# A change to a kernel

A Trainium2 kernel in raw Bass. Each change is traced through the code before it is run; then its result is given, and at the end why.

## The inputs

The reference program's inputs, by name, type and shape:

~~~text
x: float32 [4, 128, 512]
ctx_1024: float32 [4, 2048, 512]
_lenS2: int32 [4]
L0_xattn_Wq: float32 [512, 1024]
L0_xattn_Wk: float32 [512, 1024]
L0_xattn_Wv: float32 [512, 1024]
L0_xattn_Wo: float32 [1024, 512]
L0_xattn_q_norm_w: float32 [64]
L0_xattn_k_norm_w: float32 [64]
L0_attn_w_qkv: float32 [512, 3, 16, 64]
L0_attn_b_qkv: float32 [3, 16, 64]
L0_attn_w_out: float32 [16, 64, 512]
L0_attn_b_out: float32 [512]
L0_ffn_w_gate: float32 [1536, 512]
L0_ffn_w_up: float32 [1536, 512]
L0_ffn_w_down: float32 [512, 1536]
~~~

## The kernel

This version passes the check below. Parts that the changes do not touch are left out, as marked.

~~~python
from contextlib import ExitStack
import concourse.bass as bass
from concourse import mybir
F32 = mybir.dt.float32
F32R = mybir.dt.float32r
F16 = mybir.dt.float16
BF16 = mybir.dt.bfloat16
I32 = mybir.dt.int32
ALU = mybir.AluOpType
ACT = mybir.ActivationFunctionType
AX_X = mybir.AxisListType.X
ABSMAX = bass.bass_isa.ReduceOp.absmax
P = 128
B = 4
D = 512
KD = D // P
S = 2048
HEADS, HD = 16, 64
E = HEADS * HD
# ... lines 20 to 25 left out
GROUPS = HEADS // 2
# ... lines 27 to 29 left out
CTX_RAWS, KTS, VS, PROBS, PTS, QS = 4, 6, 11, 6, 3, 3
PIECES = 3 * 12
WGROUP = 4
# ... lines 33 to 38 left out
MIN_SCALE = 1e-12
ROUND = 1.5 * 2.0 ** 23
VW = HD + 1
FF = 1536
KF = FF // P
# ... lines 44 to 47 left out
C_UP, W_UP = 256.0, 8192.0
CW = 1.0 / (C_UP * W_UP)
Q_UP, K_UP, V_UP, P_UP = 32.0, 1024.0, 16.0, 4096.0
# ... lines 51 to 56 left out
def wait(eng, semaphore, value):
    if not isinstance(value, int) or value > 0:
        eng.wait_ge(semaphore, value)
def program(nc, x, ctx_t, lens, wq, wk, wv, wo, q_norm, k_norm, w_qkv, b_qkv, w_out, b_out,
            w_gate, w_up, w_down, out):
    with ExitStack() as whole:
        of_stage = [None, []]
        def sb(name, shape, dt, ctx=whole):
            return ctx.enter_context(nc.sbuf_tensor(name, shape, dt))
        def sems(ctx, names):
            handles = [nc.alloc_semaphore(n) for n in names.split()]
            if ctx is not of_stage[0]:
                of_stage[:] = [ctx, []]
                def give_back(held=of_stage[1]):
                    nc.clear_and_free_semaphores(held)
                    nc.all_engine_barrier()
                ctx.callback(give_back)
            of_stage[1].extend(handles)
            return handles
        pair = [whole.enter_context(nc.psum_tensor(f"pair{i}", [P, 4, 256], F32)) for i in range(3)]
        bank = [pair[i // 2][:, 2 * (i % 2):2 * (i % 2) + 2, :].rearrange("p a n -> p (a n)") for i in range(6)]
        bank += [whole.enter_context(nc.psum_tensor(f"bank{i}", [P, 512], F32)) for i in (6, 7)]
        resid = sb("resid", [P, B, D], F32)
        q_kept = nc.dram_tensor("q_kept", [B, HALVES, P, 2, HH, P], F16, kind="Internal").ap()
        w_kept = nc.dram_tensor("w_kept", [PIECES, P, 2 * D], F16, kind="Internal").ap()
        ident = sb("ident", [P, P], F32)
        ident16 = sb("ident16", [P, P], F16)
        half_neg = sb("half_neg", [P, 64], F32)
        side_kept = nc.dram_tensor("side_kept", [SIDES, P, 2 * D], F16, kind="Internal").ap()
        x_tops, bqk = sb("x_tops", [P, B], F32), sb("bqk", [P, HEADS], F32)
        raws = sb("raws", [P, CTX_RAWS * D], F32)
# ... lines 88 to 96 left out
        wt = [w_qkv_at[:, j // 8, j // 2 % 4, j % 2 * E:(j % 2 + 1) * E] if j < 16 else w_qkv_at[:, (j - 16) // 4, j % 4, 2 * E:3 * E]
              for j in range(2 * KF)]
        wt = [t.rearrange("p (a i) -> p a i", i=P) for t in wt]
        side_in = sems(whole, " ".join(f"side_in{i}" for i in range(DRAINED // 4)))
        ot_in = sems(whole, "ot_in0 ot_in1")
        xt_in = sems(whole, " ".join(f"xt_in{i}" for i in range(B)))
        wt_in = sems(whole, " ".join(f"wt_in{i}" for i in range(PIECES // WGROUP)))
        with ExitStack() as attn:
            ot = sb("ot", [P, B, 2, GROUPS, P], F16, attn)
            o_parts = [sb(f"o_parts{i}", [P, 2, P], F16, attn) for i in range(2)]
            prologue(nc, sems, sb, bank, locals())
# ... lines 108 to 115 stand in the diff
        wq_hi, wq_lo = (sb(n, [P, KD, E], F32R, c) for n in ("wq_hi", "wq_lo"))
        raw = [sb(f"w_raw{i}", [P, E], F32, c) for i in range(RAWS)]
# ... lines 118 to 121 left out
        xn = sb("xn", [P, B, D], F32, c)
        xt_hi, xt_lo = (sb(n, [P, KD, B * P], F32R, c) for n in ("xt_hi", "xt_lo"))
# ... lines 124 to 128 left out
        q_n, q_w = ([xn[:, 2 * j + i, :].rearrange("p (h d) -> p h d", h=HH) for i in range(2)] for j in range(2))
# ... lines 130 to 132 left out
        w_in = sems(c, " ".join(f"w_in{i}" for i in range(RAWS)))
        consts, stat, agg, v_eps, rs, x_n, x_tr, x_hi, x_lo = sems(
            c, "consts stat agg v_eps rs x_n x_tr x_hi x_lo")
        wh_done, wl_done, wnorm = sems(c, "wh_done wl_done wnorm")
        qp_done, sq_done, raw_done, ss_done, ms_done, rinv_done, qn_done, qw_done = sems(
# ... lines 138 to 142 left out
        block = c.enter_context(nc.Block())
# ... lines 144 to 154 left out
        def _(sp):
            for b in range(B):
                sp.dma_start(resid[:, b, :], g["x"][b]).then_inc(x_in, 16)
            for i, n in enumerate(("q_norm", "k_norm")):
                sp.dma_start(qk_norm[:, i, :], g[n].partition_broadcast(P)).then_inc(norm_in, 16)
            for j in range(3 * KD):
                wait(sp, wl_done, j - RAWS + 1)
                sp.dma_start(raw[j % RAWS][:, :], g[("wq", "wk", "wv")[j // KD]].rearrange(
                    "(k p) n -> p k n", p=P)[:, j % KD, :]).then_inc(w_in[j % RAWS], 16)
            for m in range(UNITS):
                sp.wait_ge(st_a, m + 1)
                sp.wait_ge(st_b, m + 1)
                sp.dma_start(g["q_kept"][unit(m)[0], unit(m)[1]], q_st[m % 2][:, :, :, :]).then_inc(q_out[m % 2], 16)
            for i in range(2):
                sp.wait_ge(q_out[i], 16 * UNITS // 2)
        @block.gpsimd
        def _(pool):
            nc.gpsimd.memset(ident[:, :], 0.0).then_inc(consts, 1)
            nc.gpsimd.memset(ident16[:, :], 0.0).then_inc(consts, 1)
            nc.gpsimd.memset(half_neg[:, :], -0.5).then_inc(consts, 1)
            pool.wait_ge(consts, 3)
            for t in (ident, ident16):
                nc.gpsimd.affine_select(out=t[:, :], in_=t[:, :], compare_op=ALU.not_equal, fill=1.0, base=0,
                                        pattern=[[-1, P]], channel_multiplier=1).then_inc(consts, 1)
            pool.wait_ge(agg, B)
            nc.gpsimd.tensor_scalar(var_eps[:, :], mean_var[:, :, 1], LN_EPS, None, ALU.add).then_inc(v_eps, 1)
            pool.wait_ge(v_eps, 1)
            nc.gpsimd.tensor_tensor(rstd[:, :], var_eps[:, :], half_neg[:, 0:B], ALU.pow).then_inc(rs, 1)
            pool.wait_ge(wnorm, 1)
            for n in range(UNITS + 1):
                if n < UNITS:
                    pool.wait_ge(ss_done, n + 1)
                    nc.gpsimd.tensor_scalar(q_ms[:, n, :], q_ss[:, n, :], 1.0 / HD, RMS_EPS, ALU.mult,
                                            ALU.add).then_inc(ms_done, 1)
                    pool.wait_ge(ms_done, n + 1)
                    nc.gpsimd.tensor_tensor(q_rinv[:, n, :], q_ms[:, n, :], half_neg[:, 0:HH],
                                            ALU.pow).then_inc(rinv_done, 1)
                if n >= 1:
                    m = n - 1
                    pool.wait_ge(qn_done, m + 1)
                    wait(pool, lo_done, m - 1)
                    nc.gpsimd.tensor_tensor(q_w[m % 2][:, :, :], q_n[m % 2][:, :, :],
                                            norm_w[:, :].unsqueeze(1).to_broadcast([P, HH, HD]),
                                            ALU.mult).then_inc(qw_done, 1)
        @block.tensor
        def _(pe):
            pe.wait_ge(consts, 5)
            for b in range(B):
                pe.wait_ge(x_n, b + 1)
                for k in range(KD):
                    mm = nc.tensor.transpose(bank[b][:, k * P:(k + 1) * P], xn[:, b, k * P:(k + 1) * P], ident[:, :])
                mm.then_inc(x_tr, 1)
            for n in range(UNITS + 3):
                if n < UNITS:
                    b, half, _ = unit(n)
                    pe.wait_ge(x_lo, min(n + 1, B))
                    wait(pe, raw_done, n - 3)
                    project(nc, bank[n % 4][:, :], [xt_hi[:, k, b * P:(b + 1) * P] for k in range(KD)],
                            [xt_lo[:, k, b * P:(b + 1) * P] for k in range(KD)],
                            [wq_hi[:, k, half * 512:(half + 1) * 512] for k in range(KD)],
                            [wq_lo[:, k, half * 512:(half + 1) * 512] for k in range(KD)],
                            (lambda k: pe.wait_ge(wl_done, k + 1)) if n == 0 else None).then_inc(qp_done, 1)
                if n >= 3:
                    m = n - 3
                    pe.wait_ge(lo_done, m + 1)
                    pe.wait_ge(hi2_done, m + 1)
                    wait(pe, st_a, m)
                    for h in range(HH):
                        mm = nc.tensor.transpose(t_a[:, h * P:(h + 1) * P],
                                                 stack[m % 2][:, h, 0:2, :].rearrange("p a d -> p (a d)"), ident16[:, :])
                    mm.then_inc(tr_a, 1)
                    wait(pe, st_b, m)
                    for h in range(HH):
                        mm = nc.tensor.transpose(t_b[:, h * P:(h + 1) * P],
                                                 stack[m % 2][:, h, 1:3, :].rearrange("p a d -> p (a d)"), ident16[:, :])
                    mm.then_inc(tr_b, 1)
# ... lines 231 to 326 left out
def project(nc, to, x_hi, x_lo, w_hi, w_lo, between=None):
    n = len(x_hi)
    for k in range(n):
        if between:
            between(k)
        nc.tensor.matmul(to, x_hi[k], w_hi[k], start=(k == 0), stop=False)
        nc.tensor.matmul(to, x_hi[k], w_lo[k], start=False, stop=False)
        mm = nc.tensor.matmul(to, x_lo[k], w_hi[k], start=False, stop=(k == n - 1))
    return mm
def cross_attention(nc, sems, sb, bank, g):
    with ExitStack() as c:
        half_neg, wkv_hi, wkv_lo, ctx_raw, ctx_hi, ctx_lo = (
            g[n] for n in ("half_neg", "wkv_hi", "wkv_lo", "ctx_raw", "ctx_hi", "ctx_lo"))
        resid, ot, xt, wo_at, w_qkv_at, side_kept, side_in, ot_in, xt_in, o_parts, bqk = (
            g[n] for n in ("resid", "ot", "xt", "wo_at", "w_qkv_at", "side_kept", "side_in", "ot_in", "xt_in", "o_parts", "bqk"))
# ... lines 342 to 369 left out
        NB = D // BLOCK
# ... lines 371 to 375 left out
        w_up = [sb(f"w_up{i}", [P, NB], F32, c) for i in range(2)]
        xn = [w_raw[i][:, :, :].rearrange("p a i -> p (a i)") for i in range(2)]
        xn_parts = w_parts
        rec_done, oh_done, ol_done, op_done, r_done, stat, agg, v_eps, rs, xn_done, xh_done, xl_done = sems(
            c, "o_rec_done o_high_done o_low_done op_done r_done ln1_stat ln1_agg ln1_v_eps ln1_rs xn_done xh_done xl_done")
# ... lines 381 to 392 left out
        lens_in, ready, lens_done, left_done, mask_done = sems(c, "lens_in ready lens_done left_done mask_done")
# ... lines 394 to 397 left out
        pt_in = sems(c, " ".join(f"pt_in{i}" for i in range(PTS)))
# ... lines 399 to 404 left out
        turned = [bank[4 + i][:, :].bitcast(F16) for i in range(2)]
        block = c.enter_context(nc.Block())
# ... lines 407 to 436 left out
        def side_rows(j):
# ... lines 438 to 442 left out
            return g["w_qkv"][k * P:(k + 1) * P, n * D:(n + 1) * D]
        def side_home(j):
# ... lines 445 to 447 left out
            return w_qkv_at[:, :, k, n * D:(n + 1) * D]
        def weight(lag, slot):
            b, at = divmod(slot - lag, 2 * CHUNKS * GROUPS)
            j, at = divmod(at - 2 * W_FIRST, 2 * W_EVERY)
            return W_BATCH * b + j if at == 0 and 0 <= j < W_BATCH and 0 <= b < B else None
# ... lines 453 to 459 stand in the diff
            sp.dma_start(lens_i[:, :], g["lens"].partition_broadcast(P)).then_inc(lens_in, 16)
            def load(j):
# ... lines 462 to 466 left out
            for t in range(2):
                sp.dma_start(bqk[:, :].rearrange("p (i t) -> p i t", t=2)[:, :, t],
                             g["b_qkv"][t * E:(t + 1) * E].rearrange("(i p) -> p i", p=P),
                             allow_slow_non_contiguous=True).then_inc(bqk_in[0], 16)
            for slot in range(-1, LAST):
                if (n := part(EXP_LAG + 1, slot)) is not None and n < PE_TURNS:
# ... lines 473 to 510 left out
                if (u := whole_unit(4, slot)) is not None:
                    sp.wait_ge(ol_done, u + 1)
# ... lines 513 to 748 left out
        def _(pe):
            for slot in range(LAST):
                d = slot // 2
                if d < PROJS:
# ... lines 753 to 762 left out
                    mm.then_inc(proj_done, 1)
                if (n := part(PV_LAG, slot)) is not None:
# ... lines 765 to 773 left out
                    to = o_new[:, h, :]
                    for t in range(TILES):
# ... lines 776 to 778 left out
                        mm = nc.tensor.matmul(to, lo, v_hi[at % VS][:, t, h, :], start=False,
                                              stop=(k == CHUNKS - 1 and t == TILES - 1))
                    mm.then_inc(pv_done, 1)
                if (n := part(SCORE_LAG, slot)) is not None:
# ... lines 783 to 788 left out
                    for i in range(2):
                        mm = nc.tensor.matmul(scores[:, :], q_st[u % QS][:, i, h, :],
                                              kt[at % KTS][:, h, :], start=(i == 0), stop=(i == 1))
                    mm.then_inc(s_done, 1)
                if (n := part(EXP_LAG + 2, slot)) is not None and n >= PE_TURNS:
# ... lines 794 to 798 left out
                    for i in range(2 * TILES):
                        mm = nc.tensor.transpose(turned[n % 2][:, i * P:(i + 1) * P],
                                                 p_parts[n % PTS][:, i // TILES, i % TILES * P:(i % TILES + 1) * P], ident16[:, :])
                    mm.then_inc(pt_turned, 1)
                for b in range(2):
# ... lines 804 to 812 left out
                    for k in range(first, first + 2):
                        hi, lo = (ot[:, b, i, k, :] for i in range(2))
                        nc.tensor.matmul(bank[b][:, :], hi, wo_at[:, 0, k, :], start=(k == 0), stop=False)
                        nc.tensor.matmul(bank[b][:, :], hi, wo_at[:, 1, k, :], start=False, stop=False)
# ... lines 817 to 847 stand in the diff
        NORMS = [("out", 2), ("out", 3)] + [("again", b) for b in range(B)]
        RING = ([("qk", 0, i) for i in range(2)] + [("out", 2)] + [("qk", 0, i) for i in range(2, 7)] + [("out", 3)]
# ... lines 850 to 852 left out
        at = {key: n for n, key in enumerate(RING)}
        split_no = {key: sum(k[0] in ("qk", "v") for k in RING[:n + 1]) for n, key in enumerate(RING)}
        xn2 = raws[:, :].rearrange("p (b n) -> p b n", b=B)
        qk_hi, qk_lo = (sb(n, [P, HEADS, B * P], F16, c) for n in ("qk_hi", "qk_lo"))
        v_hi, v_lo = (sb(n, [P, B, HEADS, VW], F16, c) for n in ("att_v_hi", "att_v_lo"))
        probs = [sb(f"att_probs{i}", [P, 4, P], F32, c) for i in range(4)]
        p_parts = [sb(f"att_parts{i}", [P, 2, 4 * P], F16, c) for i in range(3)]
        pt = [sb(f"att_pt{i}", [P, 8, P], F16, c) for i in range(3)]
# ... lines 861 to 863 left out
        xn = [sb(f"att_xn{i}", [P, D], F32, c) for i in range(2)]
# ... lines 865 to 876 left out
        bv_in, b_out_in, bv_hi_done, bv_lo_done, ready, zeroed, b_added = sems(
            c, "bv_in b_out_in bv_hi_done bv_lo_done att_ready zeroed b_added")
        w_out_in = sems(c, "w_out_in0 w_out_in1")
        pt_in = sems(c, " ".join(f"att_pt_in{i}" for i in range(3)))
        ots_in = sems(c, "ots_in0 ots_in1")
        s_done, max_done, neg_done, exp_done, ph_done, pl_done, pv_done = sems(
            c, "att_s att_max_done att_neg att_exp att_ph att_pl att_pv")
        rec_done, o_done, oh_done, ol_done = sems(c, "att_rec_done att_o att_oh att_ol")
        stat, agg, v_eps, rs, xn_done, xh_done, xl_done, top_done = sems(
# ... lines 886 to 888 left out
        block = c.enter_context(nc.Block())
# ... lines 890 to 1001 left out
        def _(pe):
# ... lines 1003 to 1019 left out
            def values(b, n):
# ... lines 1021 to 1033 left out
                mm.then_inc(ring_done, 1)
            def out_projected(key, parts, weights):
                to = placed(key)
                for k in range(GROUPS):
# ... lines 1038 to 1040 left out
                    mm = nc.tensor.matmul(to[:, :], lo, weights[:, 0, k, :], start=False, stop=(k == GROUPS - 1))
                mm.then_inc(ring_done, 1)
# ... lines 1043 to 1052 left out
            def scored(b):
                pe.wait_ge(ring_free, at["qk", b // 2, 15] + 1)
                s = slice(b * P, (b + 1) * P)
                for i in range(GROUPS):
                    if i % 4 == 0:
                        for a in range(2):
                            j = 2 * (i // 4) + a
                            wait(pe, exp_done, 4 * (4 * (b - 1) + j + 1))
                            nc.tensor.matmul(score_bank(j)[:, :], less[:, :], beyond[:, :, :].rearrange("p h k -> p (h k)"),
                                             start=True, stop=False)
                    for q, k in ((qk_hi, qk_hi), (qk_hi, qk_lo), (qk_lo, qk_hi)):
                        for a in range(2):
                            rows = slice(HD * a, HD * (a + 1))
                            mm = nc.tensor.matmul(score_bank(2 * (i // 4) + a)[:, i % 4 * P:(i % 4 + 1) * P], q[rows, 2 * i, s],
                                                  k[rows, 2 * i + 1, s], start=False, stop=(i % 4 == 3 and q is qk_lo))
                    if i % 4 == 3:
                        mm.then_inc(s_done, 1)
            def valued(n):
# ... lines 1071 to 1075 left out
                for i in range(4):
                    h = 8 * (j // 2) + 2 * i + j % 2
                    hi, lo, to = pt[n % 3][:, i, :], pt[n % 3][:, 4 + i, :], pv[:, j % 2, i, :]
                    nc.tensor.matmul(to, hi, v_hi[:, b, h, :], start=True, stop=False)
# ... lines 1080 to 1085 stand in the diff
                if i == 7:
                    out(3)
                queries_keys(0, i)
# ... lines 1089 to 1092 left out
            for i in range(16):
                if i in (2, 5, 9, 12):
                    n = 2 * (2, 5, 9, 12).index(i)
# ... lines 1096 to 1108 left out
            valued(10)
            valued(11)
# ... lines 1111 to 1118 stand in the diff
                key, s = ("qk", half, i), slice(half * HALF, (half + 1) * HALF)
                act.wait_ge(ring_done, at[key] + 1)
                nc.scalar.activation(qk_hi[:, i, s], bank_of(key)[:, 0:HALF], ACT.Identity, bias=bqk[:, i:i + 1]).then_inc(ring_hi, 1)
            def high_v(b, n):
                key = ("v", b, n)
                act.wait_ge(ring_done, at[key] + 1)
                nc.scalar.activation(v_hi[:, b, 8 * n:8 * n + 8, 0:HD], bank_of(key)[:, :].rearrange("p (h e) -> p h e", h=8),
                                     ACT.Copy).then_inc(ring_hi, 1)
            def x_high(m):
                act.wait_ge(xn_done, m + 1)
                nc.scalar.activation(xn_parts[m][:, 0, :], xn[m][:, :], ACT.Copy).then_inc(xh_done, 1)
            def powers(n):
                act.wait_ge(neg_done, n + 1)
                wait(act, pl_done, n - 3)
                for i in range(4):
                    nc.scalar.activation(probs[n % 4][:, i, :], score_bank(n % 4)[:, i * P:(i + 1) * P], ACT.Exp, scale=SCALE,
                                         bias=neg_max[n % 2][:, i:i + 1]).then_inc(exp_done, 1)
                act.wait_ge(exp_done, 4 * (n + 1))
                wait(act, pt_in[n % 3], 16 * (n // 3))
                nc.scalar.activation(p_parts[n % 3][:, 0, :], probs[n % 4][:, :, :].rearrange("p h k -> p (h k)"),
                                     ACT.Copy).then_inc(ph_done, 1)
            def o_high(n):
                act.wait_ge(o_done, n + 1)
                wait(act, ots_in[n % 2], 16 * (n // 2))
                nc.scalar.activation(o_parts[n % 2][:, 0, :], o_n[n % 2][:, :, :].rearrange("p h e -> p (h e)"),
                                     ACT.Copy).then_inc(oh_done, 1)
            act.wait_ge(bv_in, 16)
            nc.scalar.activation(bv_hi[0:1, :], bv_row[0:1, :], ACT.Copy, scale=W2_UP).then_inc(bv_hi_done, 1)
            act.wait_ge(ready, 5)
# ... lines 1148 to 1184 left out
        def _(dve):
# ... lines 1186 to 1227 left out
            def divided(n):
# ... lines 1229 to 1233 left out
                nc.vector.tensor_tensor(o_n[n % 2][:, :, :].rearrange("p (h a) e -> p a h e", a=2), pv[:, :, :, 0:HD],
                                        rec[n % 2][:, :, :].unsqueeze(3).to_broadcast([P, 2, 4, HD]), ALU.mult).then_inc(o_done, 1)
            dve.wait_ge(bv_hi_done, 1)
            nc.vector.scalar_tensor_tensor(bv_lo[0:1, :], bv_row[0:1, :], W2_UP, bv_hi[0:1, :], ALU.mult,
                                           ALU.subtract).then_inc(bv_lo_done, 1)
# ... lines 1239 to 1287 left out
            summed(("again", 3))
            normed(("again", 3))
# ... lines 1290 to 1494 stand in the diff
                pe.wait_ge(ol_done, k + 1)
# ... lines 1496 to 1506 stand in the diff
    import concourse.bacc as _bacc
    from concourse import mybir as _mybir
# ... lines 1509 to 1512 left out
    laid = {
# ... lines 1514 to 1518 left out
        "w_qkv": whole("L0_attn_w_qkv").reshape(D, 3 * E), "b_qkv": whole("L0_attn_b_qkv").reshape(3 * E),
# ... lines 1520 to 1530 left out
~~~

## The check

Each version is built for the chip and then run in the instruction-level simulator with its race detector on. The run must end, and the outputs must be finite and agree with the reference within bounds. A version can fail by a data race, a semaphore race, a deadlock, NaN or inf, wrong values, a read of memory that it has not written, or a refusal by the build. The simulator fills memory that was never written with NaN and refuses most reads of bytes that still belong to an earlier tile.

## Change 1, to the kernel above

~~~diff
--- before.py
+++ after.py
@@ -108,8 +108,7 @@
             cross_attention(nc, sems, sb, bank, locals())
             self_attention(nc, sems, sb, bank, locals())
         wd = sb("wd", [P, KF // KD, 2, KD, KD, P], F16)
-        ffn_xn = raws[:, :].rearrange("p (b n) -> p b n", b=B)
-        feed_forward(nc, sems, sb, bank, locals(), ffn_xn, x_tops, out)
+        feed_forward(nc, sems, sb, bank, locals(), out)
 def prologue(nc, sems, sb, bank, g):
     with ExitStack() as c:
         resid, ident, ident16, half_neg = g["resid"], g["ident"], g["ident16"], g["half_neg"]
@@ -453,7 +452,7 @@
         def weight_rows(j):
             i, k = divmod(j, KF)
             if i < 2:
-                return (g["w_up"], g["w_gate"])[i][k * P:(k + 1) * P, :]
+                return (g["w_gate"], g["w_up"])[i][k * P:(k + 1) * P, :]
             return g["w_down"][k // (KF // KD) * P:(k // (KF // KD) + 1) * P, k % (KF // KD) * D:(k % (KF // KD) + 1) * D]
         @block.sync
         def _(sp):
@@ -817,31 +816,9 @@
                         mm = nc.tensor.matmul(bank[b][:, :], lo, wo_at[:, 0, k, :], start=False, stop=(k == GROUPS - 1))
                     if first + 2 == GROUPS:
                         mm.then_inc(op_done, 1)
-def turn_rows(nc, sems, sb, c, tag, rows, rows_done, ident, banks, kind=F32R):
-    xt_hi, xt_lo = (sb(tag + n, [P, KD, B * P], kind, c) for n in ("_xt_hi", "_xt_lo"))
-    as_f32 = (lambda t: t.bitcast(F32)) if kind == F32R else (lambda t: t)
-    x_tr, x_hi, x_lo = sems(c, " ".join(tag + n for n in ("_x_tr", "_x_hi", "_x_lo")))
-    def tensor(pe):
-        for b in range(B):
-            if rows_done is not None:
-                pe.wait_ge(rows_done, b + 1)
-            for k in range(KD):
-                mm = nc.tensor.transpose(banks[b][:, k * P:(k + 1) * P], rows[:, b, k * P:(k + 1) * P], ident[:, :])
-            mm.then_inc(x_tr, 1)
-    def scalar(act):
-        for b in range(B):
-            act.wait_ge(x_tr, b + 1)
-            nc.scalar.activation(xt_hi[:, :, b * P:(b + 1) * P], banks[b][:, :].rearrange("p (k q) -> p k q", k=KD),
-                                 ACT.Copy).then_inc(x_hi, 1)
-    def vector(dve):
-        for b in range(B):
-            dve.wait_ge(x_hi, b + 1)
-            nc.vector.tensor_tensor(xt_lo[:, :, b * P:(b + 1) * P], banks[b][:, :].rearrange("p (k q) -> p k q", k=KD),
-                                    as_f32(xt_hi[:, :, b * P:(b + 1) * P]), ALU.subtract).then_inc(x_lo, 1)
-    return xt_hi, xt_lo, tensor, scalar, vector, x_lo
 def self_attention(nc, sems, sb, bank, g):
     with ExitStack() as c:
-        resid, half_neg, x_tops, bqk = (g[n] for n in ("resid", "half_neg", "x_tops", "bqk"))
+        resid, half_neg, x_tops, bqk, ident = (g[n] for n in ("resid", "half_neg", "x_tops", "bqk", "ident"))
         xt, ot, w, w_out_at, raws = (g[n] for n in ("xt", "ot", "w_qkv_at", "wo_at", "raws"))
         side_in, side_kept, ot_in, xt_in, wt_in = (g[n] for n in ("side_in", "side_kept", "ot_in", "xt_in", "wt_in"))
         HALF = 2 * P
@@ -1080,6 +1057,11 @@
                     nc.tensor.matmul(to, hi, v_lo[:, b, h, :], start=False, stop=False)
                     mm = nc.tensor.matmul(to, lo, v_hi[:, b, h, :], start=False, stop=True)
                 mm.then_inc(pv_done, 1)
+            def rows_turned(b):
+                pe.wait_ge(exp_done, 16 * B)
+                pe.wait_ge(xn_done, 2 + b + 1)
+                for k in range(KD):
+                    nc.tensor.transpose(bank[2 + k][:, b * P:(b + 1) * P], xn2[:, b, k * P:(k + 1) * P], ident[:, :])
             for i in range(16):
                 if i == 2:
                     out(2)
@@ -1111,8 +1093,12 @@
             again(1)
             for n in range(12, 16):
                 valued(n)
+            rows_turned(0)
             again(2)
+            rows_turned(1)
             again(3)
+            rows_turned(2)
+            rows_turned(3)
         @block.scalar
         def _(act):
             def high_qk(half, i):
@@ -1290,205 +1276,95 @@
 def bank_pair(pair):
     return pair[:, :, :].rearrange("p (a t) n -> p a (t n)", a=2)[:, :, 0:4 * VW].rearrange("p a (h v) -> p a h v", v=VW)
 QMAX = 32767.0
-def feed_forward(nc, sems, sb, bank, g, xn, x_tops, out):
+def feed_forward(nc, sems, sb, bank, g, out):
     I16, U16 = mybir.dt.int16, mybir.dt.uint16
+    UNIT = 1.0 / 65536.0
+    X, GATE, ACTED, UP, PRODUCT = range(5)
+    UP_ACT, UP_POOL = (5, 7, 9, 11), (1, 2, 3, 4, 6, 8, 10)
     with ExitStack() as c:
-        resid, ident = g["resid"], g["ident"]
+        resid, ident, x_tops, wt, wd, wt_in = (g[n] for n in ("resid", "ident", "x_tops", "wt", "wd", "wt_in"))
+        y = g["raws"][:, :].rearrange("p (b n) -> p b n", b=B)
         up_raw = sb("up_raw", [P, KF, B * P], F32, c)
         gate_raw = sb("gate_raw", [P, KF, B * P], F32, c)
-        top2 = sb("top2", [P, 2], F32, c)
-        x_scale = sb("x_scale", [P, 1], F32, c)
-        ffn_in(nc, sems, sb, bank, g, xn, x_tops, up_raw, gate_raw, top2, x_scale)
-        ffn_out(nc, sems, sb, bank, g, up_raw, gate_raw, top2, x_scale, out)
-def scale_of(nc, dve, top, times, to, inverse, tmp, done, at):
-    nc.vector.tensor_scalar(tmp, top, times, 1.0 / QMAX, ALU.mult, ALU.mult).then_inc(done, 1)
-    dve.wait_ge(done, at + 1)
-    nc.vector.tensor_scalar(to, tmp, MIN_SCALE, None, ALU.max).then_inc(done, 1)
-    dve.wait_ge(done, at + 2)
-    nc.vector.reciprocal(inverse, to).then_inc(done, 1)
-    dve.wait_ge(done, at + 3)
-    return at + 3
-def ffn_in(nc, sems, sb, bank, g, xn, x_tops, up_raw, gate_raw, top2, x_scale):
-    I16 = mybir.dt.int16
-    PAIRS = 2 * KF
-    with ExitStack() as c:
-        ident, wt, wt_in = g["ident"], g["wt"], g["wt_in"]
-        x_top, x_gtop, x_tmp, x_inv = (sb(n, [P, 1], F32, c) for n in ("x_top", "x_gtop", "x_tmp", "x_inv"))
-        xi = sb("xi", [P, B, D], I16, c)
-        xf = sb("xf", [P, B, D], F32, c)
-        rows_done, top_done, all_done, sc_done, xi_done = sems(c, "rows_done top_done all_done sc_done xi_done")
-        xt_hi, xt_lo, turn_pe, turn_act, turn_dve, x_lo = turn_rows(nc, sems, sb, c, "ffn", xf, rows_done, ident, bank, F16)
-        tops = sb("tops", [P, 2, KF], F32, c)
-        y_done, kept_done, tops_done, mine_done, both_done = sems(c, "ffn_y ffn_kept tops_done mine_done both_done")
-        top_mine = sb("top_mine", [P, 2], F32, c)
+        up_i, gate_i = (sb(n, [P, KF, B * P], I16, c) for n in ("up_i", "gate_i"))
+        xi = up_i
+        x_hi, x_lo = (sb(n, [P, KD, B * P], F16, c) for n in ("ffn_x_hi", "ffn_x_lo"))
+        sig = [sb(f"sig{i}", [P, B * P], F32, c) for i in range(2)]
+        sig_i = [sb(f"sig_i{i}", [P, B * P], U16, c) for i in range(2)]
+        o_hi = [sb(f"o_hi{i}", [P, B * P], F16, c) for i in range(3)]
+        o_lo = [sb(f"o_lo{i}", [P, B * P], F16, c) for i in range(3)]
+        ones_row = sb("ones_row", [P, P], F32, c)
+        tops = sb("tops", [P, 4, KF], F32, c)
+        mine, one, tq, scale, inv, raw_inv = (sb(n, [P, 5], F32, c) for n in ("mine", "one", "top_q", "f_scale", "f_inv", "f_raw_inv"))
+        y_scale = sb("y_scale", [P, 1], F32, c)
+        both = sb("both", [P, 1], F32, c)
+        ready, mine_done, tr_done, one_done, spread_done = sems(c, "f_ready mine_done f_tr one_done spread_done")
+        scale_done, inv_done, raw_done, tq_done, both_done, ysc_done = sems(
+            c, "f_scale_done f_inv_done f_raw_done tq_done both_done ysc_done")
+        xi_act, xi_dve, xh_done, x_done = sems(c, "xi_act xi_dve f_xh x_done")
+        y_done, kept_done, tops_done = sems(c, "f_y_done kept_done tops_done")
+        gate_done, sig_done, sigi_done, act_done, t3_done = sems(
+            c, "gate_done sig_done sigi_done act_done t3_done")
+        gi_done, up_act, up_dve, up_pool, prod_done, t4_done = sems(
+            c, "gi_done up_act up_dve up_pool prod_done t4_done")
+        oi_done, oh_done, ol_done, down_done, rows_done, sent = sems(c, "oi_done f_oh_done f_ol_done down_done rows_done sent")
+        turned, spread = bank[0], bank[1]
+        ring = (bank[6], bank[7], bank[2], bank[3])
+        down = (bank[4], bank[5], bank[2], bank[3])
         block = c.enter_context(nc.Block())
         @block.sync
         def _(sp):
             for j in range(2 * KF, PIECES):
                 n = j - 2 * KF
-                sp.dma_start(g["wd"][:, n % (KF // KD), :, :, n // (KF // KD), :].rearrange("p a k o -> p (a k) o"),
+                sp.dma_start(wd[:, n % (KF // KD), :, :, n // (KF // KD), :].rearrange("p a k o -> p (a k) o"),
                              g["w_kept"][j].rearrange("p (a i) -> p a i", i=P)).then_inc(wt_in[j // WGROUP], 16)
+            for b in range(B):
+                sp.wait_ge(rows_done, b + 1)
+                sp.dma_start(out[b], y[:, b, :]).then_inc(sent, 16)
+            sp.wait_ge(sent, 16 * B)
         @block.gpsimd
         def _(pool):
-            pool.wait_ge(top_done, 1)
-            nc.gpsimd.partition_all_reduce(x_gtop[:, :], x_top[:, :], P, ABSMAX).then_inc(all_done, 1)
-            pool.wait_ge(mine_done, 1)
-            nc.gpsimd.partition_all_reduce(top2[:, :], top_mine[:, :], P, ABSMAX).then_inc(both_done, 1)
-        @block.vector
-        def _(dve):
-            nc.vector.tensor_reduce(x_top[:, :], x_tops[:, :], AX_X, ALU.max).then_inc(top_done, 1)
-            dve.wait_ge(all_done, 1)
-            scale_of(nc, dve, x_gtop[:, :], 1.0, x_scale[:, :], x_inv[:, :], x_tmp[:, :], sc_done, 0)
-            for b in range(B):
-                nc.vector.tensor_scalar(xi[:, b, :], xn[:, b, :], x_inv[:, 0:1], None, ALU.mult).then_inc(xi_done, 1)
-            for b in range(B):
-                dve.wait_ge(xi_done, b + 1)
-                nc.vector.tensor_copy(xf[:, b, :], xi[:, b, :]).then_inc(rows_done, 1)
-            turn_dve(dve)
-            for m in range(PAIRS):
-                dve.wait_ge(kept_done, m + 1)
-                src = (up_raw, gate_raw)[m // KF][:, m % KF, :]
-                nc.vector.tensor_reduce(tops[:, m // KF, m % KF:m % KF + 1], src, AX_X, ALU.max,
-                                        apply_absolute_value=True).then_inc(tops_done, 1)
-            dve.wait_ge(tops_done, PAIRS)
-            nc.vector.tensor_reduce(top_mine[:, :], tops[:, :, :], AX_X, ALU.max).then_inc(mine_done, 1)
-        @block.scalar
-        def _(act):
-            turn_act(act)
-            for m in range(PAIRS):
-                act.wait_ge(y_done, m + 1)
-                nc.scalar.activation((up_raw, gate_raw)[m // KF][:, m % KF, :], bank[4 + m % 4][:, :],
-                                     ACT.Copy, scale=1.0 / W_UP).then_inc(kept_done, 1)
+            nc.gpsimd.memset(ones_row[:, :], 1.0).then_inc(ready, 1)
+            for k in range(KF):
+                pool.wait_ge(sig_done, k + 1)
+                wait(pool, act_done, k - 1)
+                nc.gpsimd.tensor_scalar(sig_i[k % 2][:, :], sig[k % 2][:, :], 65536.0, None, ALU.mult).then_inc(sigi_done, 1)
+            pool.wait_ge(raw_done, 3)
+            for k in UP_POOL:
+                nc.gpsimd.tensor_scalar(up_i[:, k, :], up_raw[:, k, :], raw_inv[:, UP:UP + 1], None, ALU.mult).then_inc(up_pool, 1)
         @block.tensor
         def _(pe):
-            turn_pe(pe)
-            pe.wait_ge(x_lo, B)
-            for m in range(PAIRS):
+            def tops_turned(i):
+                pe.wait_ge(mine_done, i + 1)
+                nc.tensor.transpose(turned[0:1, 0:P], mine[:, i:i + 1], ident[:, :]).then_inc(tr_done, 1)
+            def top_spread(i):
+                pe.wait_ge(one_done, i + 1)
+                nc.tensor.matmul(spread[:, i:i + 1], ones_row[0:1, :], one[0:1, i:i + 1], start=True, stop=True).then_inc(spread_done, 1)
+            def between(m, k):
+                if m == 0:
+                    pe.wait_ge(x_done, k + 1)
+                if (m, k) == (KF, 2):
+                    tops_turned(GATE)
+                if (m, k) == (KF + 1, 0):
+                    top_spread(GATE)
+                if (m, k) == (2 * KF - 1, 1):
+                    tops_turned(ACTED)
+                if (m, k) == (2 * KF - 1, 3):
+                    top_spread(ACTED)
+            tops_turned(X)
+            pe.wait_ge(ready, 1)
+            top_spread(X)
+            for m in range(2 * KF):
                 if m % WGROUP == 0:
                     pe.wait_ge(wt_in[m // WGROUP], 16 * WGROUP)
                 wait(pe, kept_done, m - 3)
-                project(nc, bank[4 + m % 4][:, :], [wt[m][:, k, :] for k in range(KD)],
-                        [wt[m][:, KD + k, :] for k in range(KD)], [xt_hi[:, k, :] for k in range(KD)],
-                        [xt_lo[:, k, :] for k in range(KD)]).then_inc(y_done, 1)
-def ffn_out(nc, sems, sb, bank, g, up_raw, gate_raw, top2, x_scale, out):
-    I16, U16 = mybir.dt.int16, mybir.dt.uint16
-    UNIT = 1.0 / 65536.0
-    with ExitStack() as c:
-        resid = g["resid"]
-        up_i, gate_i = (sb(n, [P, KF, B * P], I16, c) for n in ("up_i", "gate_i"))
-        sig = [sb(f"sig{i}", [P, B * P], F32, c) for i in range(2)]
-        sig_i = [sb(f"sig_i{i}", [P, B * P], U16, c) for i in range(2)]
-        o_hi = [sb(f"o_hi{i}", [P, B * P], F16, c) for i in range(3)]
-        o_lo = [sb(f"o_lo{i}", [P, B * P], F16, c) for i in range(3)]
-        y_scale = sb("y_scale", [P, 1], F32, c)
-        wd, wt_in = g["wd"], g["wt_in"]
-        y = sb("y_rows", [P, B, D], F32, c)
-        tmp2, scale2, inv2, raw_inv2 = (sb(n, [P, 2], F32, c) for n in ("tmp2", "scale2", "inv2", "raw_inv2"))
-        tops3, tops4 = (sb(n, [P, KF], F32, c) for n in ("tops3", "tops4"))
-        top3, gtop3, tmp3, scale3, inv3, raw_inv3 = (sb(n, [P, 1], F32, c) for n in
-                                                     ("top3", "gtop3", "tmp3", "scale3", "inv3", "raw_inv3"))
-        top4, gtop4, tmp4, scale4, inv4, raw_inv4, both_sc = (
-            sb(n, [P, 1], F32, c) for n in ("top4", "gtop4", "tmp4", "scale4", "inv4", "raw_inv4", "both_sc"))
-        pool_up_done, ysc_done = sems(c, "pool_up_done ysc_done")
-        sc_done, inv_done, up_done, gate_done, sig_done, sigi_done, act_done, t3_done, m3_done, g3_done = sems(
-            c, "o_sc o_inv up_done gate_done sig_done sigi_done act_done t3_done m3_done g3_done")
-        inv3_done, gi_done, prod_done, t4_done, m4_done, g4_done, inv4_done, oi_done, oh_done, ol_done, down_done, y_done, sent = sems(
-            c, "inv3_done gi_done prod_done t4_done m4_done g4_done inv4_done oi_done oh_done ol_done down_done y_done sent")
-        block = c.enter_context(nc.Block())
-        @block.sync
-        def _(sp):
-            for b in range(B):
-                sp.wait_ge(y_done, b + 1)
-                sp.dma_start(out[b], y[:, b, :]).then_inc(sent, 16)
-            sp.wait_ge(sent, 16 * B)
-        on_act = [k for k in range(KF) if k % 3 == 2]
-        @block.gpsimd
-        def _(pool):
-            pool.wait_ge(inv_done, 1)
-            for k in range(KF):
-                if k not in on_act:
-                    nc.gpsimd.tensor_scalar(up_i[:, k, :], up_raw[:, k, :], raw_inv2[:, 0:1], None,
-                                            ALU.mult).then_inc(pool_up_done, 1)
-            pool.wait_ge(m3_done, 1)
-            nc.gpsimd.partition_all_reduce(gtop3[:, :], top3[:, :], P, ABSMAX).then_inc(g3_done, 1)
-            pool.wait_ge(m4_done, 1)
-            nc.gpsimd.partition_all_reduce(gtop4[:, :], top4[:, :], P, ABSMAX).then_inc(g4_done, 1)
-        @block.vector
-        def _(dve):
-            at = scale_of(nc, dve, top2[:, :], x_scale[:, 0:1], scale2[:, :], inv2[:, :], tmp2[:, :], sc_done, 0)
-            nc.vector.tensor_scalar(raw_inv2[:, :], inv2[:, :], x_scale[:, 0:1], None, ALU.mult).then_inc(inv_done, 1)
-            def top_of_gate(k):
-                dve.wait_ge(act_done, k + 1)
-                nc.vector.tensor_reduce(tops3[:, k:k + 1], gate_raw[:, k, :], AX_X, ALU.max,
-                                        apply_absolute_value=True).then_inc(t3_done, 1)
-            for k in range(KF):
-                dve.wait_ge(sig_done, k + 1)
-                nc.vector.tensor_scalar(sig_i[k % 2][:, :], sig[k % 2][:, :], 65536.0, None, ALU.mult).then_inc(sigi_done, 1)
-                if k >= 1:
-                    top_of_gate(k - 1)
-                dve.wait_ge(sigi_done, k + 1)
-                nc.vector.scalar_tensor_tensor(gate_raw[:, k, :], gate_i[:, k, :], scale2[:, 1:2], sig_i[k % 2][:, :],
-                                               ALU.mult, ALU.mult).then_inc(act_done, 1)
-            top_of_gate(KF - 1)
-            dve.wait_ge(t3_done, KF)
-            nc.vector.tensor_reduce(top3[:, :], tops3[:, :], AX_X, ALU.max).then_inc(m3_done, 1)
-            dve.wait_ge(g3_done, 1)
-            at = scale_of(nc, dve, gtop3[:, :], UNIT, scale3[:, :], inv3[:, :], tmp3[:, :], sc_done, at)
-            nc.vector.tensor_scalar(raw_inv3[:, :], inv3[:, :], UNIT, None, ALU.mult).then_inc(inv3_done, 1)
-            dve.wait_ge(up_done, len(on_act))
-            dve.wait_ge(pool_up_done, KF - len(on_act))
-            def top_of_product(k):
-                dve.wait_ge(prod_done, k + 1)
-                nc.vector.tensor_reduce(tops4[:, k:k + 1], gate_raw[:, k, :], AX_X, ALU.max,
-                                        apply_absolute_value=True).then_inc(t4_done, 1)
-            for k in range(KF):
-                dve.wait_ge(gi_done, k + 1)
-                nc.vector.tensor_tensor(gate_raw[:, k, :], gate_i[:, k, :], up_i[:, k, :], ALU.mult).then_inc(prod_done, 1)
-                if k >= 1:
-                    top_of_product(k - 1)
-            top_of_product(KF - 1)
-            dve.wait_ge(t4_done, KF)
-            nc.vector.tensor_reduce(top4[:, :], tops4[:, :], AX_X, ALU.max).then_inc(m4_done, 1)
-            nc.vector.tensor_scalar(both_sc[:, :], scale3[:, :], scale2[:, 0:1], None, ALU.mult).then_inc(m4_done, 1)
-            dve.wait_ge(m4_done, 2)
-            dve.wait_ge(g4_done, 1)
-            at = scale_of(nc, dve, gtop4[:, :], both_sc[:, 0:1], scale4[:, :], inv4[:, :], tmp4[:, :], sc_done, at)
-            nc.vector.tensor_scalar(raw_inv4[:, :], inv4[:, :], both_sc[:, 0:1], None, ALU.mult).then_inc(inv4_done, 1)
-            nc.vector.tensor_scalar(y_scale[:, :], scale4[:, :], 1.0 / W_UP, None, ALU.mult).then_inc(ysc_done, 1)
-            for k in range(KF):
-                dve.wait_ge(oi_done, k + 1)
-                wait(dve, down_done, k - 2)
-                nc.vector.tensor_copy(o_hi[k % 3][:, :], up_i[:, k, :]).then_inc(oh_done, 1)
-                dve.wait_ge(oh_done, k + 1)
-                nc.vector.tensor_tensor(o_lo[k % 3][:, :], up_i[:, k, :], o_hi[k % 3][:, :],
-                                        ALU.subtract).then_inc(ol_done, 1)
-            dve.wait_ge(ysc_done, 1)
-            for b in range(B):
-                dve.wait_ge(down_done, KF + b)
-                nc.vector.scalar_tensor_tensor(y[:, b, :], bank[b][:, :], y_scale[:, 0:1], resid[:, b, :], ALU.mult,
-                                               ALU.add).then_inc(y_done, 1)
-        @block.scalar
-        def _(act):
-            act.wait_ge(inv_done, 1)
-            def gate_int(k):
-                nc.scalar.activation(gate_i[:, k, :], gate_raw[:, k, :], ACT.Copy, scale=raw_inv2[:, 1:2]).then_inc(gate_done, 1)
-            gate_int(0)
-            for k in range(KF):
-                if k + 1 < KF:
-                    gate_int(k + 1)
-                act.wait_ge(gate_done, k + 1)
-                wait(act, sigi_done, k - 1)
-                nc.scalar.activation(sig[k % 2][:, :], gate_i[:, k, :], ACT.Sigmoid, scale=scale2[:, 1:2]).then_inc(sig_done, 1)
-                if k in on_act:
-                    nc.scalar.activation(up_i[:, k, :], up_raw[:, k, :], ACT.Copy, scale=raw_inv2[:, 0:1]).then_inc(up_done, 1)
-            act.wait_ge(inv3_done, 1)
-            for k in range(KF):
-                nc.scalar.activation(gate_i[:, k, :], gate_raw[:, k, :], ACT.Copy, scale=raw_inv3[:, 0:1]).then_inc(gi_done, 1)
-            act.wait_ge(inv4_done, 1)
-            for k in range(KF):
-                nc.scalar.activation(up_i[:, k, :], gate_raw[:, k, :], ACT.Copy, scale=raw_inv4[:, 0:1]).then_inc(oi_done, 1)
-        @block.tensor
-        def _(pe):
+                project(nc, ring[m % 4][:, :], [wt[m][:, k, :] for k in range(KD)], [wt[m][:, KD + k, :] for k in range(KD)],
+                        [x_hi[:, k, :] for k in range(KD)], [x_lo[:, k, :] for k in range(KD)],
+                        lambda k, m=m: between(m, k)).then_inc(y_done, 1)
+            tops_turned(UP)
+            top_spread(UP)
+            tops_turned(PRODUCT)
+            top_spread(PRODUCT)
             for i in range(2 * KF // WGROUP, PIECES // WGROUP):
                 pe.wait_ge(wt_in[i], 16 * WGROUP)
             for k in range(KF):
@@ -1496,11 +1372,140 @@
                 for b in range(B):
                     at = slice(b * P, (b + 1) * P)
                     down_hi, down_lo = (wd[:, k // KD, part, k % KD, :, :] for part in range(2))
-                    nc.tensor.matmul(bank[b][:, :], o_hi[k % 3][:, at], down_hi, start=(k == 0), stop=False)
-                    nc.tensor.matmul(bank[b][:, :], o_hi[k % 3][:, at], down_lo, start=False, stop=False)
-                    mm = nc.tensor.matmul(bank[b][:, :], o_lo[k % 3][:, at], down_hi, start=False, stop=(k == KF - 1))
+                    nc.tensor.matmul(down[b][:, :], o_hi[k % 3][:, at], down_hi, start=(k == 0), stop=False)
+                    nc.tensor.matmul(down[b][:, :], o_hi[k % 3][:, at], down_lo, start=False, stop=False)
+                    mm = nc.tensor.matmul(down[b][:, :], o_lo[k % 3][:, at], down_hi, start=False, stop=(k == KF - 1))
                     if b == B - 1 or k == KF - 1:
                         mm.then_inc(down_done, 1)
+        @block.scalar
+        def _(act):
+            def kept(m):
+                act.wait_ge(y_done, m + 1)
+                nc.scalar.activation((gate_raw, up_raw)[m // KF][:, m % KF, :], ring[m % 4][:, :], ACT.Copy,
+                                     scale=1.0 / W_UP).then_inc(kept_done, 1)
+            def gate_int(k):
+                nc.scalar.activation(gate_i[:, k, :], gate_raw[:, k, :], ACT.Copy, scale=raw_inv[:, GATE:GATE + 1]).then_inc(gate_done, 1)
+            act.wait_ge(inv_done, X + 1)
+            for k in range(1, KD):
+                nc.scalar.activation(xi[:, k, :], bank[2 + k][:, :], ACT.Copy, scale=inv[:, X:X + 1]).then_inc(xi_act, 1)
+            for m in range(KF + 1):
+                kept(m)
+            act.wait_ge(raw_done, 1)
+            gate_int(0)
+            for k in range(KF):
+                if k + 1 < KF:
+                    gate_int(k + 1)
+                act.wait_ge(gate_done, k + 1)
+                wait(act, sigi_done, k - 1)
+                nc.scalar.activation(sig[k % 2][:, :], gate_i[:, k, :], ACT.Sigmoid, scale=scale[:, GATE:GATE + 1]).then_inc(sig_done, 1)
+                if k + 1 < KF:
+                    kept(KF + 1 + k)
+            act.wait_ge(raw_done, 2)
+            for k in range(KF):
+                nc.scalar.activation(gate_i[:, k, :], gate_raw[:, k, :], ACT.Copy, scale=raw_inv[:, ACTED:ACTED + 1]).then_inc(gi_done, 1)
+                if k == UP_ACT[0]:
+                    act.wait_ge(raw_done, 3)
+                if k in UP_ACT:
+                    nc.scalar.activation(up_i[:, k, :], up_raw[:, k, :], ACT.Copy, scale=raw_inv[:, UP:UP + 1]).then_inc(up_act, 1)
+            act.wait_ge(raw_done, 4)
+            for k in range(KF):
+                nc.scalar.activation(up_i[:, k, :], gate_raw[:, k, :], ACT.Copy, scale=raw_inv[:, PRODUCT:PRODUCT + 1]).then_inc(oi_done, 1)
+        @block.vector
+        def _(dve):
+            def top_of_all(i):
+                dve.wait_ge(tr_done, i + 1)
+                nc.vector.tensor_reduce(one[0:1, i:i + 1], turned[0:1, 0:P], AX_X, ALU.max).then_inc(one_done, 1)
+                dve.wait_ge(spread_done, i + 1)
+            def scaled(i, times):
+                nc.vector.tensor_scalar(scale[:, i:i + 1], spread[:, i:i + 1], times, MIN_SCALE, ALU.mult, ALU.max).then_inc(scale_done, 1)
+                dve.wait_ge(scale_done, i + 1)
+                nc.vector.reciprocal(inv[:, i:i + 1], scale[:, i:i + 1]).then_inc(inv_done, 1)
+                dve.wait_ge(inv_done, i + 1)
+            def raw_inverse(i, times):
+                nc.vector.tensor_scalar(raw_inv[:, i:i + 1], inv[:, i:i + 1], times, None, ALU.mult).then_inc(raw_done, 1)
+            def top(to, src, done):
+                nc.vector.tensor_reduce(to, src, AX_X, ALU.max, apply_absolute_value=True).then_inc(done, 1)
+            nc.vector.tensor_reduce(mine[:, X:X + 1], x_tops[:, :], AX_X, ALU.max).then_inc(mine_done, 1)
+            top_of_all(X)
+            scaled(X, 1.0 / QMAX)
+            nc.vector.tensor_scalar(xi[:, 0, :], bank[2][:, :], inv[:, X:X + 1], None, ALU.mult).then_inc(xi_dve, 1)
+            for k in range(KD):
+                if k == 0:
+                    dve.wait_ge(xi_dve, 1)
+                else:
+                    dve.wait_ge(xi_act, k)
+                nc.vector.tensor_copy(x_hi[:, k, :], xi[:, k, :]).then_inc(xh_done, 1)
+                dve.wait_ge(xh_done, k + 1)
+                nc.vector.tensor_tensor(x_lo[:, k, :], xi[:, k, :], x_hi[:, k, :], ALU.subtract).then_inc(x_done, 1)
+            nc.vector.tensor_scalar(tq[:, 0:1], scale[:, X:X + 1], 1.0 / QMAX, None, ALU.mult).then_inc(tq_done, 1)
+            def top_of_raw(m):
+                dve.wait_ge(kept_done, m + 1)
+                top(tops[:, m // KF, m % KF:m % KF + 1], (gate_raw, up_raw)[m // KF][:, m % KF, :], tops_done)
+            for m in range(KF):
+                top_of_raw(m)
+            dve.wait_ge(tops_done, KF)
+            nc.vector.tensor_reduce(mine[:, GATE:GATE + 1], tops[:, 0, :], AX_X, ALU.max).then_inc(mine_done, 1)
+            dve.wait_ge(tq_done, 1)
+            top_of_all(GATE)
+            scaled(GATE, tq[:, 0:1])
+            raw_inverse(GATE, scale[:, X:X + 1])
+            for k in range(KF):
+                dve.wait_ge(sigi_done, k + 1)
+                nc.vector.scalar_tensor_tensor(gate_raw[:, k, :], gate_i[:, k, :], scale[:, GATE:GATE + 1], sig_i[k % 2][:, :],
+                                               ALU.mult, ALU.mult).then_inc(act_done, 1)
+                if k < KF - 1:
+                    top_of_raw(KF + k)
+                dve.wait_ge(act_done, k + 1)
+                top(tops[:, 2, k:k + 1], gate_raw[:, k, :], t3_done)
+            dve.wait_ge(t3_done, KF)
+            nc.vector.tensor_reduce(mine[:, ACTED:ACTED + 1], tops[:, 2, :], AX_X, ALU.max).then_inc(mine_done, 1)
+            top_of_all(ACTED)
+            scaled(ACTED, UNIT / QMAX)
+            raw_inverse(ACTED, UNIT)
+            top_of_raw(2 * KF - 1)
+            dve.wait_ge(tops_done, 2 * KF)
+            nc.vector.tensor_reduce(mine[:, UP:UP + 1], tops[:, 1, :], AX_X, ALU.max).then_inc(mine_done, 1)
+            top_of_all(UP)
+            scaled(UP, tq[:, 0:1])
+            raw_inverse(UP, scale[:, X:X + 1])
+            nc.vector.tensor_scalar(both[:, :], scale[:, ACTED:ACTED + 1], scale[:, UP:UP + 1], None, ALU.mult).then_inc(both_done, 1)
+            dve.wait_ge(both_done, 1)
+            nc.vector.tensor_scalar(tq[:, 1:2], both[:, :], 1.0 / QMAX, None, ALU.mult).then_inc(tq_done, 1)
+            dve.wait_ge(raw_done, 3)
+            def top_of_product(k):
+                dve.wait_ge(prod_done, k + 1)
+                top(tops[:, 3, k:k + 1], gate_raw[:, k, :], t4_done)
+            for k in range(KF):
+                if k in UP_ACT:
+                    dve.wait_ge(up_act, UP_ACT.index(k) + 1)
+                elif k in UP_POOL:
+                    dve.wait_ge(up_pool, UP_POOL.index(k) + 1)
+                else:
+                    nc.vector.tensor_scalar(up_i[:, k, :], up_raw[:, k, :], raw_inv[:, UP:UP + 1], None, ALU.mult).then_inc(up_dve, 1)
+                    dve.wait_ge(up_dve, 1)
+                dve.wait_ge(gi_done, k + 1)
+                nc.vector.tensor_tensor(gate_raw[:, k, :], gate_i[:, k, :], up_i[:, k, :], ALU.mult).then_inc(prod_done, 1)
+                if k:
+                    top_of_product(k - 1)
+            top_of_product(KF - 1)
+            dve.wait_ge(t4_done, KF)
+            nc.vector.tensor_reduce(mine[:, PRODUCT:PRODUCT + 1], tops[:, 3, :], AX_X, ALU.max).then_inc(mine_done, 1)
+            dve.wait_ge(tq_done, 2)
+            top_of_all(PRODUCT)
+            scaled(PRODUCT, tq[:, 1:2])
+            raw_inverse(PRODUCT, both[:, 0:1])
+            nc.vector.tensor_scalar(y_scale[:, :], scale[:, PRODUCT:PRODUCT + 1], 1.0 / W_UP, None, ALU.mult).then_inc(ysc_done, 1)
+            for k in range(KF):
+                dve.wait_ge(oi_done, k + 1)
+                wait(dve, down_done, k - 2)
+                nc.vector.tensor_copy(o_hi[k % 3][:, :], up_i[:, k, :]).then_inc(oh_done, 1)
+                dve.wait_ge(oh_done, k + 1)
+                nc.vector.tensor_tensor(o_lo[k % 3][:, :], up_i[:, k, :], o_hi[k % 3][:, :], ALU.subtract).then_inc(ol_done, 1)
+            dve.wait_ge(ysc_done, 1)
+            for b in range(B):
+                dve.wait_ge(down_done, KF + b)
+                nc.vector.scalar_tensor_tensor(y[:, b, :], down[b][:, :], y_scale[:, 0:1], resid[:, b, :], ALU.mult,
+                                               ALU.add).then_inc(rows_done, 1)
 _OUTS = [((4, 128, 512), "float32")]
 def kernel(**inputs):
     import numpy as _np
~~~

### Trace

1. The diff, hunk by hunk.
 - Caller: `ffn_xn` is dropped; `feed_forward` now takes only `g` and `out`.
 - `weight_rows`: rows 0 to 11 now come from `w_gate`, 12 to 23 from `w_up`.
 - `turn_rows` is removed; `self_attention` also fetches `ident`.
 - `rows_turned(b)` is added to the self-attention PE stream: fp32 transposes of `xn2` into `bank[2..5]`, columns b*128 on.
 - `feed_forward`: one block replaces two. New are the `ring` banks (6, 7, 2, 3), the `down` banks (4, 5, 2, 3), `turned` = bank 0, `spread` = bank 1, and the five-column `mine`, `one`, `scale`, `inv`, `raw_inv`. `xi` aliases `up_i` and `y` aliases `raws`. Pool all-reduces are replaced by a PE transpose, a DVE maximum and a K=1 matmul.
 - Down-projection: targets change from `bank[b]` to `down[b]`. The new scalar and vector streams follow.

2. Weight order. `wt[m]` for m = 0..11 now holds gate. `kept` writes `(gate_raw, up_raw)[m // KF]`, so m = 0..11 fills `gate_raw`. The DVE `top_of_raw` uses the same tuple with `tops[:, m // KF, ...]`; row 0 feeds `mine[GATE]` and row 1 feeds `mine[UP]`. The swap is carried through.

3. `rows_turned`. It waits `exp_done >= 16 * B` = 64: `powers(n)` gives four per n, so n = 0..15 gives 64, and the score reads are over. `xn_done >= 2 + b + 1` matches `NORMS`, where ("again", b) has index 2 + b. Which banks `placed` gives to ("again", 2) and ("again", 3), and who last read banks 2 to 5, is in left-out lines; nothing is concluded there. The transposes carry no increment, but the block end lies between them and the next block.

4. X scale. DVE writes `mine[:, 0]` and `mine_done` = 1. PE `tops_turned(X)` turns [128, 1] into `turned[0:1, 0:128]`, fp32 to fp32. DVE waits `tr_done` 1, reduces into `one[0:1, 0:1]`, and PE waits `one_done` 1 and `ready` 1 (Pool's memset of `ones_row`). The matmul contracts over one partition and gives [128, 1] in `spread`. DVE waits `spread_done` 1, then `scaled`. Operands are written first under these names. Only partition 0 of `one` is written and only it is read.

5. Could a later `top_spread` clear an earlier column? `start=True` clears the bank's written bits, not its data, as the Trainium skill's PSUM page states, and each column is one complete group. DVE reads column i in `scaled` and waits `scale_done`, before the next `mine` increment that lets PE proceed. Bank 0 is likewise read before `one_done`, before the next `mine`. No two-engine overlap is found.

6. `xi` and the ring. DVE reads bank 2 into `xi[:, 0]`; ACT reads banks 3 to 5 into `xi[:, 1..3]` after `inv_done` 1. DVE waits `xi_dve` 1 and `xi_act` 1, 2, 3 before `x_hi`, `x_lo`. PE project m = 0 waits `x_done` 1..4, so all reads of banks 2 and 3 are over before m = 2 and m = 3 write them. `up_i` is rewritten only after `raw_done` 3, long after `xi` is last read.

7. Ring trips. m = 4 waits `kept_done` 1, m = 12 waits 9, m = 23 waits 20; each frees the bank of m - 4. At (12, 2) PE waits `mine_done` 2, which needs `kept_done` 12, hence `y_done` 12: m = 11 is complete. At (13, 0) it waits `one_done` 2, which DVE gives after `tq_done` 1 and `tr_done` 2. ACT runs `kept(0..12)`; `kept(12)` waits `y_done` 13, and PE at m = 12 waits only on `mine_done` 2, already reachable. Then ACT waits `raw_done` 1, reachable through (13, 0). No cycle at GATE.

8. The gate loop, first trips. ACT k = 0: `gate_int(0)`, `gate_int(1)`, sigmoid 0, `kept(13)`. Pool: `sig_done` 1, `sigi_done` 1. DVE: `sigi_done` 1, product, `act_done` 1, `top_of_raw(12)` on `kept_done` 13, then `tops[:, 2, 0]`. Middle, k = 5: sigmoid 5 waits `sigi_done` 4, then `kept(18)` waits `y_done` 19; PE m = 18 waits `kept_done` 15, already met. It flows.

9. The end of the gate loop: does ACT's `kept` meet PE's ACTED exchange in the right order? KF = 1536 // 128 = 12. ACT runs sigmoid k, then `if k + 1 < KF: kept(KF + 1 + k)`. At k = 10 the test is 11 < 12, so `kept(23)` runs after sigmoid 10 and before sigmoid 11. `kept(23)` begins with `act.wait_ge(y_done, m + 1)`, that is 24.

10. `y_done` 24 comes from the last matmul of project m = 23. In that project `between(23, 1)` meets `(m, k) == (2 * KF - 1, 1)` and calls `tops_turned(ACTED)`, with `pe.wait_ge(mine_done, i + 1)`, i = 2, so 3. `between(k)` is called before the matmuls of k, so k = 1, 2, 3 of m = 23 stand behind this wait.

11. `mine_done` 3 is the reduction into `mine[:, ACTED:ACTED + 1]`. Before it DVE has `dve.wait_ge(t3_done, KF)`, 12, needing the DVE loop's k = 11, which waits `sigi_done` 12. Pool gives that after `sig_done` 12, which is ACT's sigmoid 11. Sigmoid 11 stands behind `kept(23)` on ACT.

12. Is there another source? `mine_done` is incremented only in order X, GATE, ACTED, UP, PRODUCT; UP needs `kept_done` 24 and follows ACTED on DVE. `sig_done` comes only from the sigmoid line. `y_done` comes only from `project(...)`, one per m. The chain is ACT (`y_done` 24) → PE (`mine_done` 3) → DVE (`sigi_done` 12) → Pool (`sig_done` 12) → ACT. ACT's instructions wait in order, since the Trainium skill's engine pages give ScalarE a strict FIFO. The cycle does not depend on timing.

13. Remaining places. The UP split covers 5, 7, 9, 11 on ACT, 1, 2, 3, 4, 6, 8, 10 on Pool and 0 on DVE: all twelve. `down` banks 2 and 3 are reused after `kept` reads, long before. The Pool operands lie in SBUF. `x_hi` and `x_lo` (8 KiB) stand where `y_rows` (8 KiB) stood in the removed `ffn_out` scope, so the space is close to that scope's. Nothing there comes earlier as a certain fault.

14. Weighing. The unseen bank assignment around `rows_turned` could carry a race, but no printed line shows one. The four-engine cycle at m = 23 follows on every schedule from printed lines. The forecast is that the run stops there, with ACT, PE, DVE and Pool waiting on one another.

Verdict before the run: it deadlocks (chance of passing: 3 in 100).

### Result

The version deadlocked.

~~~text
DeadlockException: Deadlock detected!
simulate(): machine quiescent with 53 timeline(s) still parked — deadlock:
  core 0 I-24438: parked on SemWait { wait: SyncWait { sync_type: semaphore, id: 156, ant_name: Some("rows_done"), wait_mode: sem_ge_imm, wait_value: Some(1), wait_reg: None }, receive_overhead_ns: 0 }
  core 0 I-24481: parked on SemWait { wait: SyncWait { sync_type: semaphore, id: 142, ant_name: Some("sig_done"), wait_mode: sem_ge_imm, wait_value: Some(12), wait_reg: None }, receive_overhead_ns: 8 }
  core 0 I-24812: parked on SemWait { wait: SyncWait { sync_type: semaphore, id: 124, ant_name: Some("mine_done"), wait_mode: sem_ge_imm, wait_value: Some(3), wait_reg: None }, receive_overhead_ns: 29 }
~~~

## Trying a fix

Steps 9 to 12 name this fault: PE's `mine_done` 3 and Pool's `sig_done` 12 are its parked waits; `rows_done` 1 only follows. `kept(23)` must follow sigmoid 11, as DVE's `top_of_raw(2 * KF - 1)` follows ACTED; moving it keeps PE's exchange inside project 23.

~~~diff
--- before.py
+++ after.py
@@ -1399,6 +1399,7 @@
                 wait(act, sigi_done, k - 1)
                 nc.scalar.activation(sig[k % 2][:, :], gate_i[:, k, :], ACT.Sigmoid, scale=scale[:, GATE:GATE + 1]).then_inc(sig_done, 1)
-                if k + 1 < KF:
+                if k + 2 < KF:
                     kept(KF + 1 + k)
+            kept(2 * KF - 1)
             act.wait_ge(raw_done, 2)
             for k in range(KF):
~~~

Trips 0 to 9 keep m = 13 to 22, so DVE's last in-loop `kept_done` 23 is met. Sigmoid 11 then needs no `y_done` 24, and `mine_done` 3 lets PE finish m = 23 before `kept(23)`. The total stays 24 and PE's last ring wait is 20. The remaining risk is a race or wrong values in the product, UP and down-projection phases, which the deadlock hid; their printed waits trace cleanly. Chance of passing: 80 in 100.

The patched version passed the check.

The run confirms that the cycle is gone and that the phases behind it pass the simulator's check; the patched version was not run on a chip. The patch cures the fault by reordering one ACT call. It gives up only draining m = 23 ahead of sigmoid 11, an order that could not complete. The ACTED exchange could instead move behind PE's projection loop, at the cost of its place inside that project.

## Why change 1 failed

A wait can be met only if no work that leads to its increment is queued behind it on the same engine. ScalarE's queue is strict FIFO, as step 12 says. Before the change, all `kept_done` increments belonged to a block that ended before the sigmoid block began, and Pool took the maximum across partitions, with no step on PE.

A chip would hang as well: the Trainium skill's debugging page counts an unsatisfiable set of semaphore waits as a cause of hangs, and no timing breaks this one.

The trace in hindsight. The forecast of a deadlock was right, and steps 9 to 12 decided it. Recounted, KF = 12, the 24 projections and the ring waits 1, 9 and 20 hold. Step 7's "only" is too strong: at m = 12 PE also waits `wt_in[3]` and `kept_done` 9, and both are met, since PE went on to reach its wait in m = 23. Step 3 left `placed` and the earlier readers of banks 2 to 5 to left-out lines; the patched version passes with that code, so the simulator's check finds no fault there. Step 13's space remark was an estimate; the build reached simulation, which settles it.

To carry over. When a scale exchange is hooked inside a producer's matmul group, check for every trip of the consumer loop, the last included, whether draining that group is queued ahead of work that the exchange itself waits for.
